# A change to a kernel

A Trainium2 kernel in raw Bass. Each change is traced through the code before it is run; then its result is given, and at the end why.

## The inputs

The reference program's inputs, by name, type and shape:

~~~text
x: float32 [32, 128, 512]
fside_16xSxS_0: float32 [16, 128, 128]
cond_64: float32 [32, 64]
mask_BxS_bk0: bool [32, 128]
mask_BxS_bf1: bool [32, 128]
L0_cond_g_in: float32 [512]
L0_cond_null_attn_bias: float32 [16]
L0_cond_Wq: float32 [512, 1024]
L0_cond_Wkv: float32 [512, 128]
L0_cond_Wo: float32 [1024, 512]
L0_cond_g_out: float32 [512]
L1_cond_g_norm: float32 [512]
L1_cond_Wq: float32 [512, 1024]
L1_cond_Wkv: float32 [512, 128]
L1_cond_q_scale: float32 [64]
L1_cond_k_scale: float32 [64]
L1_cond_null_attn_bias: float32 [16]
L1_cond_w0: float32 [1, 512]
L1_cond_b0: float32 [512]
L1_cond_g0: float32 [512]
L1_cond_w1: float32 [512, 512]
L1_cond_b1: float32 [512]
L1_cond_g1: float32 [512]
L1_cond_w2: float32 [512, 16]
L1_cond_b2: float32 [16]
L1_cond_Wout: float32 [1024, 512]
L1_cond_g_out: float32 [512]
~~~

## The kernel

This version passes the check below. Parts that the changes do not touch are left out, as marked.

~~~python
from contextlib import ExitStack
import concourse.bass as bass
from concourse import mybir
ALU = mybir.AluOpType
ACT = mybir.ActivationFunctionType
AX = mybir.AxisListType
F32 = mybir.dt.float32
F32R = mybir.dt.float32r
I32 = mybir.dt.int32
U8 = mybir.dt.uint8
P = 128
B = 32
D = 512
H = 16
DH = 64
INNER = H * DH
LAYERS = 2
N = LAYERS * B
KC = D // P
OC = INNER // P
QKV = INNER + 2 * DH
HALF = P // 2
LOW = P + 2
UP = HALF + 2
LOWS = 2 * LOW
GW = 2 * LOW + 2 * UP
PW = 2 * P + 2 * HALF
G = 4
HG = H // G
PARTS = [(0, 6), (6, 6), (12, 4)]
EPS = 1e-5
TINY = 1e-24
BIG = 1e38
FIRST, LAST = 3, B - 4
def low_blocks(t):
    return t[:, 0:LOWS].rearrange("p (e j) -> p e j", e=2)
def up_blocks(t):
    return t[:, LOWS:GW].rearrange("p (e j) -> p e j", e=2)
def block_columns(k):
    return (k * LOW, (k + 1) * LOW) if k < 2 else (LOWS + (k - 2) * UP, LOWS + (k - 1) * UP)
def part_columns(p):
    first, count = PARTS[p]
    return first * DH, QKV if p == len(PARTS) - 1 else (first + count) * DH
def count(m, d=0):
    layer, b = m
    return b + (layer * B + 1 + d)
def wait(e, sem, m, d=0, by=1):
    value = count(m, d) * by
    if not (isinstance(value, int) and value <= 0):
        e.wait_ge(sem, value)
def wait_in_layer1(e, sem, m, d=0):
    value = m[1] + (1 + d)
    if not (isinstance(value, int) and value <= 0):
        e.wait_ge(sem, value)
def step_count(at):
    return count(at(3)) if at(3) is not None else count(at(-1), 4)
def is_item(m, layer, b):
    return isinstance(m[1], int) and m == (layer, b)
def opens_layer(m):
    return is_item(m, m[0], 0)
def stream(e, step, between=None):
    def straight(first, last):
        for n in range(first, last):
            if between:
                between(n)
            step(lambda d, n=n: ((n + d) // B, (n + d) % B) if 0 <= n + d < N else None)
    straight(-3, FIRST)
    for layer in range(LAYERS):
        with e.Fori(FIRST, LAST + 1) as i:
            step(lambda d: (layer, i + d))
        straight(layer * B + LAST + 1, (layer + 1) * B + FIRST if layer + 1 < LAYERS else N + 1)
def build(nc, x, bias0, cond, mask0, mask1, g_in, null_bias, wq, wkv, wo, g_out, q_scale, k_scale,
          w0, b0, g0, w1, b1, g1, w2, b2, out):
    x_mid = nc.dram_tensor("x_mid", (B, P, D), F32, kind="Internal").ap()
    table = nc.dram_tensor("bias_table", (H, P, 2 * P), F32, kind="Internal").ap()
    x_of = [x, x_mid]
    out_of = [x_mid, out]
    with ExitStack() as ctx:
        def sb(name, shape, dt=F32):
            return ctx.enter_context(nc.sbuf_tensor(name, shape, dt))
        def psum(name):
            return ctx.enter_context(nc.psum_tensor(name, [P, 512], F32))
        def sem(name):
            return ctx.enter_context(nc.semaphore(name))
        def sems(name, n):
            return [sem(f"{name}{i}") for i in range(n)]
        wq_h = sb("wq_h", [P, KC, QKV], F32R)
        wq_l = sb("wq_l", [P, KC, QKV], F32R)
# ... lines 89 to 91 left out
        wo_raw = sb("wo_raw", [P, OC, D])
        bias = sb("bias", [P, LAYERS, G, GW])
        causal = sb("causal", [P, P])
        causal_low = sb("causal_low", [P, P])
        causal_up = sb("causal_up", [P, HALF])
        mask = sb("mask", [P, LAYERS, B, P], U8)
        g_in_sb = sb("g_in_sb", [P, LAYERS, KC])
        g_out_sb = sb("g_out_sb", [P, LAYERS, D])
        null_bias_sb = sb("null_bias_sb", [P, LAYERS, H])
        null_k = sb("null_k", [P, DH])
        null_k_col = sb("null_k_col", [P, 1])
        qs_col = sb("qs_col", [P, 1])
        ks_col = sb("ks_col", [P, 1])
        null_kn = sb("null_kn", [P, LAYERS])
        null_v = sb("null_v", [P, DH])
        null_v_col = sb("null_v_col", [P, 1])
# ... lines 108 to 124 left out
        var_eps = sb("var_eps", [P, 2])
# ... lines 126 to 184 left out
        net_step = sem("net_step")
# ... lines 186 to 191 left out
        var_eps_done = sem("var_eps_done")
        rstd_done = sem("rstd_done")
# ... lines 194 to 229 left out
        WQ_LOADS = [1, 1, 2]
        SMALL_LOADS = 12 + 2 * LAYERS
        BIAS_LOADS = 8
        ROW_LOADS = 2 * LAYERS
        NET_LOADS = 8
# ... lines 235 to 239 left out
        def _(e):
            def load_wq(layer):
                for p, (first, n) in enumerate(PARTS):
                    cols = slice(first * DH, (first + n) * DH)
                    e.dma_start(wq_raw[:, :, cols], wq[layer][:, cols].rearrange("(c p) n -> p c n", p=P))\
                        .then_inc(wq_loaded[p], 16)
                e.dma_start(wq_raw[:, :, INNER:QKV], wkv[layer].rearrange("(c p) n -> p c n", p=P))\
                    .then_inc(wq_loaded[2], 16)
            def load_wo(layer):
                e.dma_start(wo_raw[:, :, :], wo[layer].rearrange("(c p) n -> p c n", p=P)).then_inc(wo_loaded, 16)
            def row(v):
                return v.rearrange("(a n) -> a n", a=1)
            def small(dst, src, **how):
                e.dma_start(dst, src, **how).then_inc(small_loaded, 16)
# ... lines 254 to 266 left out
            def low_and_up(layer, pair):
                rows = slice(pair * HALF, (pair + 1) * HALF)
                groups = bias[rows, layer, :, :]
                low = groups[:, :, 0:LOWS].rearrange("p g (e j) -> p g e j", e=2)[:, :, :, 2:LOW]
                up = groups[:, :, LOWS:GW].rearrange("p g (e j) -> p g e j", e=2)[:, :, :, 2:UP]
                return low, up
            def load_bias0():
                heads = bias0.rearrange("(g r e) i j -> r i g e j", g=G, r=2)
                for pair in range(2):
                    low, up = low_and_up(0, pair)
                    for k in range(2):
                        e.dma_start(low[:, :, k, :], heads[pair, HALF:P, :, k, :]).then_inc(bias0_loaded, 16)
                        e.dma_start(up[:, :, k, :], heads[pair, 0:HALF, :, k, 0:HALF]).then_inc(bias0_loaded, 16)
            def load_bias1():
                line, head = 2 * P - 1, 2 * P * P
                for pair in range(2):
                    low, up = low_and_up(1, pair)
                    for dst, first, keys in ((low, HALF, P), (up, 0, HALF)):
                        for k in range(2):
                            shifted = bass.AP(table.tensor, (2 * pair + k) * head + first * line + P - 1,
                                              [[line, HALF], [HG * head, G], [1, keys]])
                            e.dma_start(dst[:, :, k, :], shifted).then_inc(bias1_loaded, 16)
            def step(at):
                if (m := at(-1)) is not None:
                    if is_item(m, 0, 0):
                        e.wait_ge(net_step, TABLE)
                    wait(e, x_out_ready, m, -1)
                    e.dma_start(x_res[:, :], x_of[m[0]][m[1]]).then_inc(res_loaded, 16)
                if (m := at(3)) is not None:
                    wait(e, xn_ready, m, -1)
                    if m[0] == 1:
                        e.wait_ge(x_stored, (m[1] + 1) * 16)
                    e.dma_start(x_in[:, :], x_of[m[0]][m[1]]).then_inc(x_loaded, 16)
                if (m := at(-1)) is not None:
                    wait(e, x_out_ready, m)
                    e.dma_start(out_of[m[0]][m[1]], x_out).then_inc(x_stored, 16)
            def between(n):
                if n == -2:
                    load_wq(0)
                if n == -1:
                    load_wo(0)
                    load_bias0()
                    for layer in range(LAYERS):
                        e.dma_start(g_out_sb[:, layer, :], row(g_out[layer]).broadcast_to([P, D])).then_inc(rows_loaded, 16)
                        m = (mask0, mask1)[layer].rearrange("(a b) s -> a b s", a=1)
# ... lines 312 to 327 left out
        def _(e):
# ... lines 329 to 336 left out
            def net_deviation(ve):
                e.wait_ge(net_step, ve)
                e.tensor_tensor(rstd[:, 0:1], var_eps[:, 0:1], minus_half[:, 0:1], ALU.pow).then_inc(net_step, 1)
            net_deviation(VE1)
            def blocks_of(layer, rows):
                groups = bias[rows, layer, :, :]
                return [groups[:, :, 0:LOWS].rearrange("p g (e j) -> p g e j", e=2),
                        groups[:, :, LOWS:GW].rearrange("p g (e j) -> p g e j", e=2)]
            def causal_masks():
# ... lines 346 to 360 left out
            def place_nulls():
                e.memset(mask_row[:, 0:2], 0.0)
                e.wait_ge(small_loaded, 16 * SMALL_LOADS)
                placed = 0
                for layer in range(LAYERS):
                    for blocks in blocks_of(layer, slice(0, P)):
                        last = e.memset(blocks[:, :, :, 1], -BIG)
                last.then_inc(nulls_placed, 1)
                for layer in range(LAYERS):
                    for pair in range(2):
                        rows = slice(pair * HALF, (pair + 1) * HALF)
                        of_pair = null_bias_sb[rows, layer, :].rearrange("p (g r e) -> p r g e", g=G, r=2)
                        for blocks in blocks_of(layer, rows):
# ... lines 374 to 377 left out
            def mask_bias0():
                e.wait_ge(bias0_loaded, 16 * BIAS_LOADS)
                e.wait_ge(causal_ready, 4)
                low, up = blocks_of(0, slice(0, P))
                for blocks, seen, keys in ((low, causal_low, P), (up, causal_up, HALF)):
                    keyed = blocks[:, :, :, 2:2 + keys]
                    for g in range(G):
                        last = e.tensor_tensor(keyed[:, g, :, :], keyed[:, g, :, :],
                                               seen[:, :].unsqueeze(1).broadcast_to([P, 2, keys]), ALU.add)
                last.then_inc(causal_ready, 1)
            def between(n):
                if n == -2:
                    causal_masks()
                    place_nulls()
                if n == -1:
                    for c in range(OC):
                        e.wait_ge(wo_h_ready, c + 1)
                        last = e.tensor_tensor(wo_l[:, c, :], wo_raw[:, c, :], wo_h[:, c, :].bitcast(F32), ALU.subtract)
                    last.then_inc(wo_ready, 2)
                    net_deviation(VE2)
                    mask_bias0()
            def masked_bias(m, g):
                if opens_layer(m):
                    if m[0] == 0:
                        e.wait_ge(causal_ready, 5)
                    else:
                        e.wait_ge(bias1_loaded, 16 * BIAS_LOADS)
                if g < 2:
                    wait(e, mask_ready, m)
                wait(e, s_ready[(g + 2) % G], m, -1 if g < 2 else 0)
                to, of = bias_g[:, g % 2, :], bias[:, m[0], g, :]
                e.tensor_tensor(low_blocks(to), low_blocks(of),
                                mask_row[:, :].unsqueeze(1).broadcast_to([P, 2, LOW]), ALU.add)
                e.tensor_tensor(up_blocks(to), up_blocks(of),
                                mask_row[:, 0:UP].unsqueeze(1).broadcast_to([P, 2, UP]), ALU.add)\
                    .then_inc(bias_ready[g], 1)
            def normalise(m, g):
                wait(e, rden_ready[g], m)
                wait(e, pt_psum[(g + 2) % G], m, -1 if g < 2 else 0)
                of, to, r = p_raw[:, g % 2, :], p_sb[:, g % 2, :], rden[:, HG * g:HG * (g + 1)].unsqueeze(2)
                e.tensor_tensor(to[:, 0:2 * P].rearrange("p (e j) -> p e j", e=2), low_blocks(of)[:, :, 2:LOW],
                                r[:, 0:2, :].broadcast_to([P, 2, P]), ALU.mult)
                e.tensor_tensor(to[:, 2 * P:PW].rearrange("p (e j) -> p e j", e=2), up_blocks(of)[:, :, 2:UP],
                                r[:, 2:4, :].broadcast_to([P, 2, HALF]), ALU.mult).then_inc(p_ready[g], 1)
            def norms(m, p):
                if m[0] == 0:
                    return
                first, n = PARTS[p]
                n += p == 2
                wait_in_layer1(e, q_sum[p], m)
                e.nop(nofuse=True)
                e.tensor_scalar(ssc[:, first:first + n], ss[:, first:first + n], TINY, None, ALU.max)\
                    .then_inc(q_clamp[p], 1)
                wait_in_layer1(e, q_clamp[p], m)
                e.tensor_tensor(rnorm[:, first:first + n], ssc[:, first:first + n], minus_half[:, 0:n], ALU.pow)\
                    .then_inc(q_norm[p], 1)
            def inverse_deviations(at):
                e.wait_ge(var_eps_done, step_count(at))
                e.tensor_tensor(rstd[:, :], var_eps[:, :], minus_half[:, 0:2], ALU.pow).then_inc(rstd_done, 1)
            def step(at):
                def on(d, stage, *which):
                    if at(d) is not None:
                        stage(at(d), *which)
                on(0, masked_bias, 2)
                on(0, normalise, 0)
                on(1, norms, 0)
                on(0, masked_bias, 3)
                on(1, norms, 1)
                on(0, normalise, 1)
                on(1, norms, 2)
                on(0, normalise, 2)
                on(1, masked_bias, 0)
                on(0, normalise, 3)
                on(1, masked_bias, 1)
                inverse_deviations(at)
            stream(e, step, between)
        @block.scalar
        def _(e):
            def net_load(dst, src):
                e.dma_start(dst, src).then_inc(net_loaded, 16)
            def row(v):
                return v.rearrange("(a n) -> a n", a=1).broadcast_to([P, D])
            net_load(w0_b, w0.broadcast_to([P, D]))
            net_load(b0_b, row(b0))
            net_load(g_b[0], row(g0))
            net_load(g_b[1], row(g1))
            net_load(b1_b, row(b1))
            net_load(w1_sb[:, :, :], w1.rearrange("(c p) n -> p c n", p=P))
            net_load(w2_sb[:, :, :], w2.rearrange("(c p) n -> p c n", p=P))
            net_load(b2_col[:, :], b2.rearrange("(h a) -> h a", a=1))
            def net_silu(gain, exp):
                e.wait_ge(net_step, gain)
                e.activation(net_e, net, ACT.Exp, scale=-1.0).then_inc(net_step, 1)
            def net_copy(tp, copy):
                e.wait_ge(net_step, tp)
                e.activation(net_t, bank_t[:, :].rearrange("p (c t) -> p c t", c=KC), ACT.Copy).then_inc(net_step, 1)
            def project_weights(layer, p):
                first, n = PARTS[p]
                lo, hi = first * DH, QKV if p == 2 else (first + n) * DH
                e.wait_ge(wq_loaded[p], 16 * WQ_LOADS[p] * (layer + 1))
                e.wait_ge(small_loaded, 16 * SMALL_LOADS)
                if layer:
                    e.wait_ge(q_psum[p], B)
                for c in range(KC):
                    e.activation(wq_h[:, c, lo:hi], wq_raw[:, c, lo:hi], ACT.Copy, scale=g_in_sb[:, layer, c:c + 1])\
                        .then_inc(wq_h_ready[p], 1)
                if p == 2 and layer == 0:
                    output_weights(0, 0)
                    output_weights(0, 1)
            def output_weights(layer, half):
                e.wait_ge(wo_loaded, 16 * (layer + 1))
                if layer:
                    e.wait_ge(wo_half[half], B)
                for c in range(4 * half, 4 * half + 4):
                    e.activation(wo_h[:, c, :], wo_raw[:, c, :], ACT.Copy).then_inc(wo_h_ready, 1)
            def split_xt(m):
                wait(e, xt_psum, m)
                wait(e, q_psum[2], m, -1)
                e.activation(xt_h[:, :, :], bank_t[:, :].rearrange("p (c t) -> p c t", c=KC), ACT.Copy)\
                    .then_inc(xt_h_ready, 1)
            def q_out(m, p):
                first, n = PARTS[p]
                wait(e, q_psum[p], m)
                if m[0] == 0:
                    wait(e, qt_psum[1], m, -1)
                    e.activation(q_nat[:, first * DH:(first + n) * DH], bank_q[p % 2][:, 0:n * DH], ACT.Copy)\
                        .then_inc(q_done[p] if p < 2 else q_copied, 1)
                else:
                    n += p == 2
                    wait_in_layer1(e, q_sum[(p + 2) % 3], m, 0 if p else -1)
                    e.activation(squares[:, 0:n * DH], bank_q[p % 2][:, 0:n * DH], ACT.Square)\
                        .then_inc(squares_ready[p], 1)
            def split_qt(m, half):
                wait(e, qt_psum[half], m)
                wait(e, s_psum[2 * half + 1], m, -1)
                e.activation(qt_h[:, 2 * half:2 * half + 2, :, :],
                             bank_t[:, :].rearrange("p (g u t) -> p g u t", g=2, u=2),
                             ACT.Copy).then_inc(qt_h_ready[half], 1)
            def split_kt(m):
                wait(e, kt_psum, m)
                wait(e, s_psum[3], m, -1)
                for half in range(2):
                    r = slice(half * DH, (half + 1) * DH)
                    last = e.activation(kt_h[r, half, 2:LOW], bank_t[r, 0:P], ACT.Copy)
                last.then_inc(kt_h_ready, 1)
            def split_v(m):
                wait(e, q_done[2], m)
                wait(e, pv_psum[1], m, -1)
                for half in range(2):
                    e.activation(v_h[:, half, half * DH:(half + 1) * DH], v_raw[:, :], ACT.Copy)
                for half in range(2):
                    r = slice(half * DH, (half + 1) * DH)
                    last = e.activation(v_h[r, 2, r], v_raw[0:HALF, :], ACT.Copy)
                last.then_inc(v_h_ready, 1)
            def exps(m, g):
                wait(e, neg_m_ready[g], m)
                wait(e, p_ready[(g + 2) % G], m, -1 if g < 2 else 0)
                for k in range(HG):
                    h = HG * g + k
                    lo, hi = block_columns(k)
                    last = e.activation(p_raw[:, g % 2, lo:hi], s_sb[:, g % 2, lo:hi], ACT.Exp,
                                        bias=neg_m[:, h:h + 1], accum_out=esum[:, h:h + 1])
                last.then_inc(exp_ready[g], 1)
            def split_pt(m, g):
                wait(e, pt_psum[g], m)
                wait(e, pv_psum[g // 2], m, -1)
                e.activation(pt_h[:, g, :], bank_p[:, 0:PW], ACT.Copy).then_inc(pt_h_ready[g], 1)
            def split_ot(m, half):
                wait(e, pv_psum[half], m)
                wait(e, wo_half[half], m, -1)
                e.activation(ot_h[:, 4 * half:4 * half + 4, :], bank_o[:, :].rearrange("p (c t) -> p c t", c=4),
                             ACT.Identity, bias=null_v_col[:, :]).then_inc(ot_h_ready[half], 1)
            def step(at):
                def on(d, stage, *which):
                    if at(d) is not None:
                        stage(at(d), *which)
                on(1, split_xt)
                on(1, start_weights)
                on(0, exps, 0)
                on(1, q_out, 0)
                on(1, next_weights, 0)
                on(0, exps, 1)
                on(1, q_out, 1)
                on(1, next_weights, 1)
                on(0, exps, 2)
                on(0, split_v)
                on(0, split_pt, 0)
                on(-1, split_ot, 1)
                on(1, q_out, 2)
                on(1, next_weights, 2)
                on(0, start_copy)
                on(1, split_qt, 0)
                on(1, start_exp)
                on(0, exps, 3)
                on(0, split_pt, 1)
                on(-1, next_output, 0)
                on(1, split_qt, 1)
                on(0, split_pt, 2)
                on(1, split_kt)
                on(0, split_ot, 0)
                on(0, split_pt, 3)
                on(-1, next_output, 1)
            def start_weights(m):
                if is_item(m, 0, 0):
                    project_weights(0, 2)
            def start_exp(m):
                if is_item(m, 0, 0):
                    net_silu(GAIN2, EXP2)
            def start_copy(m):
                if is_item(m, 0, 0):
                    net_copy(TP2, TCOPY2)
            def next_output(m, half):
                if is_item(m, 0, B - 1):
                    output_weights(1, half)
            def next_weights(m, p):
                if is_item(m, 0, B - 1):
                    project_weights(1, p)
            net_silu(GAIN1, EXP1)
# ... lines 596 to 600 left out
        def _(e):
# ... lines 602 to 606 left out
            e.wait_ge(small_loaded, 16 * SMALL_LOADS)
            e.tensor_scalar(null_kn[:, 0:1], null_k_col[:, :], DH ** -0.5, None, ALU.mult)
            e.tensor_tensor(ks_col[:, :], ks_col[:, :], qs_col[:, :], ALU.mult)
            e.tensor_tensor(nk_sq[:, :], null_k[:, :], null_k[:, :], ALU.mult).then_inc(nk_step, 1)
# ... lines 611 to 616 left out
            e.wait_ge(nk_step, 3)
            e.tensor_scalar(nk_ss[:, 0:1], nk_ss[:, 1:2], TINY, None, ALU.max).then_inc(nk_step, 1)
            e.wait_ge(consts_ready, 4)
            e.wait_ge(nk_step, 5)
            e.tensor_tensor(null_kn[:, 1:2], ks_col[:, :], nk_ss[:, 1:2], ALU.mult).then_inc(nk_step, 1)
            e.wait_ge(nk_step, 6)
            def project_weights(layer, p):
                first, n = PARTS[p]
                lo, hi = first * DH, QKV if p == 2 else (first + n) * DH
                if layer:
                    e.wait_ge(q_psum[p], B)
                for c in range(KC):
                    e.wait_ge(wq_h_ready[p], KC * layer + c + 1)
                    last = e.scalar_tensor_tensor(out=wq_l[:, c, lo:hi], in0=wq_raw[:, c, lo:hi],
                                                  scalar=g_in_sb[:, layer, c:c + 1],
                                                  in1=wq_h[:, c, lo:hi].bitcast(F32),
                                                  op0=ALU.mult, op1=ALU.subtract)
                last.then_inc(wq_ready[p], 1)
            def output_weights(layer, half):
                for c in range(4 * half, 4 * half + 4):
                    e.wait_ge(wo_h_ready, OC * layer + c + 1)
                    last = e.tensor_tensor(wo_l[:, c, :], wo_raw[:, c, :], wo_h[:, c, :].bitcast(F32), ALU.subtract)
                last.then_inc(wo_ready, 1)
            def net_norm(pre, st, mv, ve, rstd_step, cen, gain, g):
                e.wait_ge(net_step, pre)
                e.bn_stats(moments[:, 0, :], net).then_inc(net_step, 1)
                e.wait_ge(net_step, st)
                e.bn_aggr(mean_var[:, 0, :], moments[:, 0, :]).then_inc(net_step, 1)
                e.wait_ge(net_step, mv)
                e.tensor_scalar(var_eps[:, 0:1], mean_var[:, 0, 1:2], EPS, None, ALU.add).then_inc(net_step, 1)
                e.wait_ge(net_step, rstd_step)
                e.tensor_scalar(net, net, mean_var[:, 0, 0:1], rstd[:, 0:1], ALU.subtract, ALU.mult)\
                    .then_inc(net_step, 1)
                e.wait_ge(net_step, cen)
                e.tensor_tensor(net, net, g, ALU.mult).then_inc(net_step, 1)
            def net_silu(exp, plus, rec, quarters=range(4)):
                if 0 in quarters:
                    e.wait_ge(net_step, exp)
                    e.tensor_scalar(net_e, net_e, 1.0, None, ALU.add).then_inc(net_step, 1)
                    e.wait_ge(net_step, plus)
                for k in quarters:
                    part = net_e[:, k * P:(k + 1) * P]
                    last = e.reciprocal(part, part)
                if 3 in quarters:
                    last.then_inc(net_step, 1)
                    e.wait_ge(net_step, rec)
                    e.tensor_tensor(net, net, net_e, ALU.mult).then_inc(net_step, 1)
            def net_first_layer():
                e.wait_ge(net_loaded, 16 * NET_LOADS)
                e.wait_ge(consts_ready, 4)
                e.tensor_copy(pos[:, :], pos_i[:, :]).then_inc(net_step, 1)
                e.wait_ge(net_step, POS)
                e.scalar_tensor_tensor(out=net, in0=w0_b, scalar=pos[:, :], in1=b0_b, op0=ALU.mult, op1=ALU.add)\
                    .then_inc(net_step, 1)
                net_norm(PRE1, ST1, MV1, VE1, RSTD1, CEN1, GAIN1, g_b[0])
                net_silu(EXP1, PLUS1, REC1)
            def net_second_layer():
                e.wait_ge(net_step, MM1)
                e.tensor_tensor(net, bank_y[:, :], b1_b, ALU.add).then_inc(net_step, 1)
                net_norm(PRE2, ST2, MV2, VE2, RSTD2, CEN2, GAIN2, g_b[1])
            def net_table():
                e.wait_ge(net_step, MM2)
                e.memset(table_sb[:, P:2 * P], -BIG)
                e.tensor_scalar(table_sb[:, 0:P], bank_y[0:H, 0:P], b2_col[:, :], None, ALU.add).then_inc(net_step, 1)
            def x_stats(m):
                wait(e, x_loaded, m, by=16)
                e.bn_stats(moments[:, 0, :], x_in[:, :]).then_inc(x_moments, 1)
            def y_stats(m):
                wait(e, wo_half[1], m)
                e.bn_stats(moments[:, 1, :], bank_y[:, :]).then_inc(y_moments, 1)
            def means_variances(at):
                last = None
                for i, (d, stats) in enumerate(((3, x_moments), (-1, y_moments))):
                    if at(d) is not None:
                        wait(e, stats, at(d))
                        e.nop(nofuse=True)
                        last = e.bn_aggr(mean_var[:, i, :], moments[:, i, :])
                last.then_inc(mean_var_done, 1)
                e.wait_ge(mean_var_done, step_count(at))
                e.tensor_scalar(var_eps[:, :], mean_var[:, :, 1], EPS, None, ALU.add).then_inc(var_eps_done, 1)
            def ln_apply(m):
                wait(e, rstd_done, m)
                wait(e, xt_psum, m, -1)
                e.tensor_scalar(xn[:, :], x_in[:, :], mean_var[:, 0, 0:1], rstd[:, 0:1], ALU.subtract, ALU.mult)\
                    .then_inc(xn_ready, 1)
            def split_xt(m):
                wait(e, xt_h_ready, m)
                e.tensor_tensor(xt_l[:, :, :], bank_t[:, :].rearrange("p (c t) -> p c t", c=KC),
                                xt_h[:, :, :].bitcast(F32), ALU.subtract).then_inc(xt_ready, 1)
            def q_sums(m, p):
                if m[0] == 0:
                    return
                first, n = PARTS[p]
                n += p == 2
                wait_in_layer1(e, squares_ready[p], m)
                e.reduce_sum(ss[:, first:first + n], squares[:, 0:n * DH].rearrange("p (h d) -> p h d", h=n), AX.X)\
                    .then_inc(q_sum[p], 1)
            def q_scale_out(m, p):
                first, n = PARTS[p]
                bank = bank_q[p % 2]
# ... lines 717 to 725 left out
                if p < 2:
                    return
                k0, v0 = n * DH, (n + 1) * DH
                k2 = bank[:, k0:v0].unsqueeze(1).broadcast_to([P, 2, DH])
                wait(e, kt_psum, m, -1)
                if m[0] == 0:
                    wait(e, q_copied, m)
                    e.tensor_scalar(k_nat[:, :, :], k2, DH ** -0.5, None, ALU.mult)
                else:
                    e.scalar_tensor_tensor(out=k_nat[:, :, :], in0=k2, scalar=rnorm[:, H:H + 1],
                                           in1=k_mul[:, :].unsqueeze(1).broadcast_to([P, 2, DH]),
# ... lines 737 to 739 left out
            def split_qt(m, half):
                wait(e, qt_h_ready[half], m)
                gs = slice(2 * half, 2 * half + 2)
                e.tensor_tensor(qt_l[:, gs, :, :], bank_t[:, :].rearrange("p (g u t) -> p g u t", g=2, u=2),
                                qt_h[:, gs, :, :].bitcast(F32), ALU.subtract).then_inc(qt_ready[half], 1)
            def split_kt(m):
                wait(e, kt_h_ready, m)
                for half in range(2):
                    r = slice(half * DH, (half + 1) * DH)
                    last = e.tensor_tensor(kt_l[r, half, 2:LOW], bank_t[r, 0:P], kt_h[r, half, 2:LOW].bitcast(F32),
                                           ALU.subtract)
                if opens_layer(m):
                    null_key(m[0])
                else:
                    last.then_inc(kt_ready, 1)
            def null_key(layer):
                for half in range(2):
                    r = slice(half * DH, (half + 1) * DH)
                    last = e.tensor_copy(kt_h[r, half, 0:1], null_kn[r, layer:layer + 1])
                last.then_inc(nk_step, 1)
                e.wait_ge(nk_step, 7 + layer)
                for half in range(2):
                    r = slice(half * DH, (half + 1) * DH)
                    last = e.tensor_tensor(kt_l[r, half, 0:1], null_kn[r, layer:layer + 1],
                                           kt_h[r, half, 0:1].bitcast(F32), ALU.subtract)
                last.then_inc(kt_ready, 1)
            def split_v(m):
                wait(e, v_h_ready, m)
                for half in range(2):
                    r = slice(half * DH, (half + 1) * DH)
                    e.tensor_tensor(v_l[:, half, r], v_raw[:, :], v_h[:, half, r].bitcast(F32), ALU.subtract)
                for half in range(2):
                    r = slice(half * DH, (half + 1) * DH)
                    last = e.tensor_tensor(v_l[r, 2, r], v_raw[0:HALF, :], v_h[0:HALF, 0, 0:DH].bitcast(F32),
                                           ALU.subtract)
                last.then_inc(v_ready, 1)
            def take_mask(m):
                if opens_layer(m):
                    e.wait_ge(rows_loaded, 16 * ROW_LOADS)
                wait(e, bias_ready[3], m, -1)
                e.tensor_scalar(mask_row[:, 2:LOW], mask[:, m[0], m[1], :], -1.0, BIG, ALU.add, ALU.mult)\
                    .then_inc(mask_ready, 1)
            def scores(m, g):
                hs = slice(HG * g, HG * (g + 1))
                wait(e, s_psum[g], m)
                wait(e, bias_ready[g], m)
                wait(e, exp_ready[(g + 2) % G], m, -1 if g < 2 else 0)
                e.tensor_tensor(s_sb[:, g % 2, :], bank_s[g % 2][:, 0:GW], bias_g[:, g % 2, :], ALU.add)\
                    .then_inc(s_ready[g], 1)
                wait(e, s_ready[g], m)
                e.reduce_max(neg_m[:, HG * g:HG * g + 2], low_blocks(s_sb[:, g % 2, :]), AX.X, negate=True)
                e.reduce_max(neg_m[:, HG * g + 2:HG * g + 4], up_blocks(s_sb[:, g % 2, :]), AX.X, negate=True)\
                    .then_inc(neg_m_ready[g], 1)
            def sums(m, g):
                hs = slice(HG * g, HG * (g + 1))
                wait(e, exp_ready[g], m)
                e.reciprocal(rden[:, hs], esum[:, hs]).then_inc(rden_ready[g], 1)
            def split_pt(m, g):
                wait(e, pt_h_ready[g], m)
                e.tensor_tensor(pt_l[:, g, :], bank_p[:, 0:PW], pt_h[:, g, :].bitcast(F32), ALU.subtract)\
                    .then_inc(pt_ready[g], 1)
            def split_ot(m, half):
                cs = slice(4 * half, 4 * half + 4)
                wait(e, ot_h_ready[half], m)
                e.scalar_tensor_tensor(out=ot_l[:, cs, :], in0=bank_o[:, :].rearrange("p (c t) -> p c t", c=4),
                                       scalar=null_v_col[:, :], in1=ot_h[:, cs, :].bitcast(F32),
                                       op0=ALU.add, op1=ALU.subtract).then_inc(ot_ready[half], 1)
            def y_center(m):
                wait(e, mean_var_done, m, 4)
                e.scalar_tensor_tensor(out=y_t, in0=bank_y[:, :], scalar=mean_var[:, 1, 0:1], in1=g_out_sb[:, m[0], :],
                                       op0=ALU.subtract, op1=ALU.mult).then_inc(y_out_of_psum, 1)
            def y_finish(m):
                wait(e, rstd_done, m, 4)
                wait(e, y_out_of_psum, m)
                wait(e, res_loaded, m, by=16)
                wait(e, x_stored, m, -1, by=16)
                e.scalar_tensor_tensor(out=x_out, in0=y_t, scalar=rstd[:, 1:2], in1=x_res[:, :],
                                       op0=ALU.mult, op1=ALU.add).then_inc(x_out_ready, 1)
            def step(at):
                def on(d, stage, *which):
                    if at(d) is not None:
                        stage(at(d), *which)
                on(1, split_xt)
                on(0, scores, 0)
                on(2, ln_apply)
                on(2, start_first_part)
                on(1, start_weights)
                on(0, scores, 1)
                on(0, sums, 0)
                on(1, q_sums, 0)
                on(0, scores, 2)
                on(0, sums, 1)
                on(1, q_scale_out, 0)
                on(1, next_weights, 0)
                on(1, q_sums, 1)
                on(0, scores, 3)
                on(1, q_scale_out, 1)
                on(1, next_weights, 1)
                on(0, split_v)
                on(1, q_sums, 2)
                on(0, split_pt, 0)
                on(0, sums, 2)
                on(-1, split_ot, 1)
                on(0, start_table)
                on(1, split_qt, 0)
                on(1, start_silu, [0])
                on(1, q_scale_out, 2)
                on(1, next_weights, 2)
                on(0, split_pt, 1)
                on(-1, next_output, 0)
                on(0, sums, 3)
                on(1, take_mask)
                on(3, x_stats)
                on(1, split_qt, 1)
                on(1, start_silu, [1])
                on(0, split_pt, 2)
                on(-1, y_stats)
                on(1, split_kt)
                on(1, start_silu, [2, 3])
                means_variances(at)
                on(0, split_ot, 0)
                on(-1, y_center)
                on(0, split_pt, 3)
                on(-1, next_output, 1)
                on(-1, y_finish)
            def start_first_part(m):
                if is_item(m, 0, 0):
                    project_weights(0, 0)
            def start_weights(m):
                if is_item(m, 0, 0):
                    project_weights(0, 2)
                    net_second_layer()
            def start_silu(m, quarters):
                if is_item(m, 0, 0):
                    net_silu(EXP2, PLUS2, REC2, quarters)
            def start_table(m):
                if is_item(m, 0, 0):
                    net_table()
            def next_output(m, half):
                if is_item(m, 0, B - 1):
                    output_weights(1, half)
            def next_weights(m, p):
                if is_item(m, 0, B - 1):
                    project_weights(1, p)
            def between(n):
                if n == -1:
                    project_weights(0, 1)
# ... lines 887 to 889 left out
        def _(e):
            e.wait_ge(consts_ready, 4)
            def product(out, passes):
                for k, (a, b) in enumerate(passes):
                    last = e.matmul(out, a, b, start=(k == 0), stop=(k == len(passes) - 1))
                return last
            def net_transposes(silu, tp):
                e.wait_ge(net_step, silu)
                for c in range(KC):
                    last = e.transpose(bank_t[:, c * P:(c + 1) * P], net[:, c * P:(c + 1) * P], ident[:, :])
                last.then_inc(net_step, 1)
            net_transposes(SILU1, TP1)
            def start_product(m):
                if is_item(m, 0, 0):
                    e.wait_ge(net_step, TCOPY1)
                    product(bank_y[:, :], [(net_t[:, c, :], w1_sb[:, c, :]) for c in range(KC)]).then_inc(net_step, 1)
            def start_table(m):
                if is_item(m, 0, 0):
                    wait(e, xt_ready, m, 1)
                    net_transposes(SILU2, TP2)
                    e.wait_ge(net_step, TCOPY2)
                    product(bank_y[0:H, 0:P], [(w2_sb[:, c, :], net_t[:, c, :]) for c in range(KC)])\
                        .then_inc(net_step, 1)
            def transpose_x(m):
                wait(e, xn_ready, m)
                if opens_layer(m) and m[0] == 0:
                    e.wait_ge(net_step, TCOPY1)
                else:
                    wait(e, kt_ready, m, -1)
                for c in range(KC):
                    last = e.transpose(bank_t[:, c * P:(c + 1) * P], xn[:, c * P:(c + 1) * P], ident[:, :])
                last.then_inc(xt_psum, 1)
            def project(m, p):
# ... lines 923 to 928 left out
                elif p == 1:
                    wait(e, q_done[1], m, -1)
                else:
                    wait(e, q_done[0], m)
                passes = []
# ... lines 934 to 937 left out
            def transpose_q(m, half):
                if half == 0:
                    wait(e, q_done[0], m)
                    wait(e, q_done[1], m)
                    wait(e, xt_ready, m)
                else:
                    wait(e, q_done[2], m)
                    wait(e, qt_ready[0], m)
# ... lines 946 to 950 left out
            def transpose_k(m):
                wait(e, qt_ready[1], m)
                e.transpose(bank_t[:, 0:P], k_nat[:, :, :].rearrange("p a d -> p (a d)"), ident[:, :])\
                    .then_inc(kt_psum, 1)
            def scores(m, g):
                if g % 2 == 0:
                    wait(e, qt_ready[g // 2], m)
                if g == 0:
                    wait(e, kt_ready, m)
                wait(e, s_ready[(g + 2) % G], m, -1 if g < 2 else 0)
                for u, cols, seen in ((1, slice(0, LOWS), LOW), (0, slice(LOWS, GW), UP)):
                    qh, ql = (t[:, g, u, :] for t in (qt_h, qt_l))
                    kh, kl = (t[:, :, 0:seen] for t in (kt_h, kt_l))
                    out = bank_s[g % 2][:, cols].rearrange("p (e j) -> p e j", e=2)
                    last = product(out, [(qh, kh), (qh, kl), (ql, kh)])
                last.then_inc(s_psum[g], 1)
            def transpose_p(m, g):
                wait(e, p_ready[g], m)
                wait(e, pt_ready[(g + 3) % G], m, -1 if g == 0 else 0)
                for k in range(PW // P):
                    cols = slice(k * P, (k + 1) * P)
                    last = e.transpose(bank_p[:, cols], p_sb[:, g % 2, cols], ident[:, :])
                last.then_inc(pt_psum[g], 1)
            def attend(m, half):
                wait(e, pt_ready[2 * half + 1], m)
                if half == 0:
                    wait(e, v_ready, m)
                wait(e, ot_ready[1 - half], m, -1 if half == 0 else 0)
                gs = slice(2 * half, 2 * half + 2)
                o = bank_o[:, :].rearrange("p (g r u i) -> p g r u i", g=2, r=2, u=2)
                def passes(k):
                    cols = slice(k * P, (k + 1) * P)
                    blocks = [t[:, gs, cols].rearrange("p g (r i) -> p g r i", r=2) for t in (pt_h, pt_l)]
                    vh, vl = (t[:, k, :] for t in (v_h, v_l))
                    return [(vh, blocks[0]), (vl, blocks[0]), (vh, blocks[1])]
                product(o[:, :, :, 0, :], passes(2))
                product(o[:, :, :, 1, :], passes(0) + passes(1)).then_inc(pv_psum[half], 1)
            def output(m, c0, c1):
                if opens_layer(m) and c0 % 4 == 0:
                    e.wait_ge(wo_ready, 2 * m[0] + c0 // 4 + 1)
                if is_item(m, 0, 0) and c0 == 0:
                    e.wait_ge(net_step, TABLE)
                if c0 == 0:
                    wait(e, y_out_of_psum, m, -1)
                if c0 % 4 == 0:
                    wait(e, ot_ready[c0 // 4], m)
                for c in range(c0, c1):
                    for k, (a, b) in enumerate(((ot_h, wo_h), (ot_h, wo_l), (ot_l, wo_h))):
                        last = e.matmul(bank_y[:, :], a[:, c, :], b[:, c, :], start=(c == 0 and k == 0),
                                        stop=(c == OC - 1 and k == 2))
                if c1 % 4 == 0:
                    last.then_inc(wo_half[c1 // 4 - 1], 1)
            def step(at):
                def on(d, stage, *which):
                    if at(d) is not None:
                        stage(at(d), *which)
                on(0, scores, 0)
                on(1, transpose_x)
                on(1, start_product)
                on(0, scores, 1)
                on(-1, attend, 1)
                on(-1, output, 0, 2)
                on(1, project, 0)
                on(0, scores, 2)
                on(1, project, 1)
                on(0, transpose_p, 0)
                on(0, scores, 3)
                on(1, project, 2)
                on(0, start_table)
                on(1, transpose_q, 0)
                on(-1, output, 2, 4)
                on(0, transpose_p, 1)
                on(-1, output, 4, 6)
                on(1, transpose_q, 1)
                on(0, transpose_p, 2)
                on(0, attend, 0)
                on(-1, output, 6, 8)
                on(1, transpose_k)
                on(0, transpose_p, 3)
            stream(e, step)
_INS = ["x", "fside_16xSxS_0", "cond_64", "mask_BxS_bk0", "mask_BxS_bf1",
        "L0_cond_g_in", "L0_cond_null_attn_bias", "L0_cond_Wq", "L0_cond_Wkv", "L0_cond_Wo", "L0_cond_g_out",
        "L1_cond_g_norm", "L1_cond_Wq", "L1_cond_Wkv", "L1_cond_q_scale", "L1_cond_k_scale",
        "L1_cond_null_attn_bias", "L1_cond_w0", "L1_cond_b0", "L1_cond_g0", "L1_cond_w1", "L1_cond_b1",
        "L1_cond_g1", "L1_cond_w2", "L1_cond_b2", "L1_cond_Wout", "L1_cond_g_out"]
def kernel(**inputs):
    import numpy as _np
    import concourse.bacc as _bacc
    from concourse import mybir as _mybir
    from concourse.bass_utils import run_bass_kernel_spmd as _run
    nc = _bacc.Bacc("TRN2", target_bir_lowering=False, num_devices=1)
    arrays, a = {}, {}
    for name in _INS:
        v = _np.ascontiguousarray(inputs[name])
        arrays[f"in_{name}"] = v
        a[name] = nc.dram_tensor(f"in_{name}", v.shape, _mybir.dt.from_np(v.dtype), kind="ExternalInput").ap()
    out = nc.dram_tensor("out_x", (B, P, D), F32, kind="ExternalOutput").ap()
# ... lines 1048 to 1054 left out
    r = _run(nc, [arrays], core_ids=[0])
    return r.results[0]["out_x"]
~~~

## The check

Each version is built for the chip and then run in the instruction-level simulator with its race detector on. The run must end, and the outputs must be finite and agree with the reference within bounds. A version can fail by a data race, a semaphore race, a deadlock, NaN or inf, wrong values, a read of memory that it has not written, or a refusal by the build. The simulator fills memory that was never written with NaN and refuses most reads of bytes that still belong to an earlier tile.

## Change 1, to the kernel above

~~~diff
--- before.py
+++ after.py
@@ -68,7 +68,7 @@
     for layer in range(LAYERS):
         with e.Fori(FIRST, LAST + 1) as i:
             step(lambda d: (layer, i + d))
-        straight(layer * B + LAST + 1, (layer + 1) * B + FIRST if layer + 1 < LAYERS else N + 1)
+        straight(layer * B + LAST + 1, (layer + 1) * B + FIRST if layer + 1 < LAYERS else N + 2)
 def build(nc, x, bias0, cond, mask0, mask1, g_in, null_bias, wq, wkv, wo, g_out, q_scale, k_scale,
           w0, b0, g0, w1, b1, g1, w2, b2, out):
     x_mid = nc.dram_tensor("x_mid", (B, P, D), F32, kind="Internal").ap()
@@ -402,7 +402,7 @@
                         e.wait_ge(causal_ready, 5)
                     else:
                         e.wait_ge(bias1_loaded, 16 * BIAS_LOADS)
-                if g < 2:
+                if g == 1:
                     wait(e, mask_ready, m)
                 wait(e, s_ready[(g + 2) % G], m, -1 if g < 2 else 0)
                 to, of = bias_g[:, g % 2, :], bias[:, m[0], g, :]
@@ -432,24 +432,26 @@
                 e.tensor_tensor(rnorm[:, first:first + n], ssc[:, first:first + n], minus_half[:, 0:n], ALU.pow)\
                     .then_inc(q_norm[p], 1)
             def inverse_deviations(at):
+                if at(3) is None and at(-1) is None:
+                    return
                 e.wait_ge(var_eps_done, step_count(at))
                 e.tensor_tensor(rstd[:, :], var_eps[:, :], minus_half[:, 0:2], ALU.pow).then_inc(rstd_done, 1)
             def step(at):
                 def on(d, stage, *which):
                     if at(d) is not None:
                         stage(at(d), *which)
-                on(0, masked_bias, 2)
+                on(0, masked_bias, 3)
                 on(0, normalise, 0)
                 on(1, norms, 0)
-                on(0, masked_bias, 3)
                 on(1, norms, 1)
                 on(0, normalise, 1)
                 on(1, norms, 2)
                 on(0, normalise, 2)
-                on(1, masked_bias, 0)
                 on(0, normalise, 3)
                 on(1, masked_bias, 1)
+                on(1, masked_bias, 0)
                 inverse_deviations(at)
+                on(1, masked_bias, 2)
             stream(e, step, between)
         @block.scalar
         def _(e):
@@ -556,15 +558,15 @@
                 on(0, exps, 0)
                 on(1, q_out, 0)
                 on(1, next_weights, 0)
+                on(0, split_v)
                 on(0, exps, 1)
                 on(1, q_out, 1)
                 on(1, next_weights, 1)
                 on(0, exps, 2)
-                on(0, split_v)
                 on(0, split_pt, 0)
-                on(-1, split_ot, 1)
                 on(1, q_out, 2)
                 on(1, next_weights, 2)
+                on(-1, split_ot, 1)
                 on(0, start_copy)
                 on(1, split_qt, 0)
                 on(1, start_exp)
@@ -685,6 +687,8 @@
                 wait(e, wo_half[1], m)
                 e.bn_stats(moments[:, 1, :], bank_y[:, :]).then_inc(y_moments, 1)
             def means_variances(at):
+                if at(3) is None and at(-1) is None:
+                    return
                 last = None
                 for i, (d, stats) in enumerate(((3, x_moments), (-1, y_moments))):
                     if at(d) is not None:
@@ -780,12 +784,12 @@
                 e.tensor_scalar(mask_row[:, 2:LOW], mask[:, m[0], m[1], :], -1.0, BIG, ALU.add, ALU.mult)\
                     .then_inc(mask_ready, 1)
             def scores(m, g):
-                hs = slice(HG * g, HG * (g + 1))
                 wait(e, s_psum[g], m)
                 wait(e, bias_ready[g], m)
                 wait(e, exp_ready[(g + 2) % G], m, -1 if g < 2 else 0)
                 e.tensor_tensor(s_sb[:, g % 2, :], bank_s[g % 2][:, 0:GW], bias_g[:, g % 2, :], ALU.add)\
                     .then_inc(s_ready[g], 1)
+            def maxima(m, g):
                 wait(e, s_ready[g], m)
                 e.reduce_max(neg_m[:, HG * g:HG * g + 2], low_blocks(s_sb[:, g % 2, :]), AX.X, negate=True)
                 e.reduce_max(neg_m[:, HG * g + 2:HG * g + 4], up_blocks(s_sb[:, g % 2, :]), AX.X, negate=True)\
@@ -820,36 +824,42 @@
                     if at(d) is not None:
                         stage(at(d), *which)
                 on(1, split_xt)
+                on(1, start_weights)
                 on(0, scores, 0)
-                on(2, ln_apply)
-                on(2, start_first_part)
-                on(1, start_weights)
+                on(0, maxima, 0)
                 on(0, scores, 1)
+                on(-2, y_center)
+                on(0, maxima, 1)
                 on(0, sums, 0)
                 on(1, q_sums, 0)
                 on(0, scores, 2)
-                on(0, sums, 1)
+                on(0, split_v)
+                on(0, maxima, 2)
                 on(1, q_scale_out, 0)
                 on(1, next_weights, 0)
                 on(1, q_sums, 1)
+                on(-2, y_finish)
                 on(0, scores, 3)
+                on(2, ln_apply)
+                on(2, start_first_part)
+                on(0, sums, 1)
+                on(1, take_mask)
                 on(1, q_scale_out, 1)
                 on(1, next_weights, 1)
-                on(0, split_v)
                 on(1, q_sums, 2)
+                on(0, sums, 2)
+                on(0, maxima, 3)
                 on(0, split_pt, 0)
-                on(0, sums, 2)
                 on(-1, split_ot, 1)
                 on(0, start_table)
+                on(1, q_scale_out, 2)
+                on(1, next_weights, 2)
                 on(1, split_qt, 0)
                 on(1, start_silu, [0])
-                on(1, q_scale_out, 2)
-                on(1, next_weights, 2)
                 on(0, split_pt, 1)
                 on(-1, next_output, 0)
+                on(3, x_stats)
                 on(0, sums, 3)
-                on(1, take_mask)
-                on(3, x_stats)
                 on(1, split_qt, 1)
                 on(1, start_silu, [1])
                 on(0, split_pt, 2)
@@ -858,10 +868,8 @@
                 on(1, start_silu, [2, 3])
                 means_variances(at)
                 on(0, split_ot, 0)
-                on(-1, y_center)
                 on(0, split_pt, 3)
                 on(-1, next_output, 1)
-                on(-1, y_finish)
             def start_first_part(m):
                 if is_item(m, 0, 0):
                     project_weights(0, 0)
@@ -1004,12 +1012,11 @@
                 def on(d, stage, *which):
                     if at(d) is not None:
                         stage(at(d), *which)
-                on(0, scores, 0)
                 on(1, transpose_x)
                 on(1, start_product)
+                on(0, scores, 0)
                 on(0, scores, 1)
                 on(-1, attend, 1)
-                on(-1, output, 0, 2)
                 on(1, project, 0)
                 on(0, scores, 2)
                 on(1, project, 1)
@@ -1017,15 +1024,16 @@
                 on(0, scores, 3)
                 on(1, project, 2)
                 on(0, start_table)
+                on(-1, output, 0, 2)
                 on(1, transpose_q, 0)
                 on(-1, output, 2, 4)
                 on(0, transpose_p, 1)
                 on(-1, output, 4, 6)
                 on(1, transpose_q, 1)
                 on(0, transpose_p, 2)
-                on(0, attend, 0)
                 on(-1, output, 6, 8)
                 on(1, transpose_k)
+                on(0, attend, 0)
                 on(0, transpose_p, 3)
             stream(e, step)
 _INS = ["x", "fside_16xSxS_0", "cond_64", "mask_BxS_bk0", "mask_BxS_bf1",
~~~

### Trace

1. The hunks in order.
- `stream` ends at N + 2, so there is one more step, n = 65, on every engine that uses it.
- `masked_bias`: `mask_ready` is waited on for g == 1 only.
- `inverse_deviations` gains an early return. The pool step now has bias 3 first, and 1, 0, 2 (item n+1) at the end; buffers `bias_g`, `mask_row`.
- Scalar step: `split_v` moves before `exps 1`, and `split_ot(-1, 1)` after `q_out 2`.
- `means_variances` gains the same early return.
- `scores` is split into `scores` and `maxima`, touching `s_sb` and `neg_m`.
- Vector step: `start_weights` comes directly after `split_xt`, `ln_apply` comes after `scores 3`, and `y_center` and `y_finish` run at d = -2. `split_v`, `sums`, `take_mask`, `x_stats` and `q_scale_out 2` also move.
- Tensor step: `transpose_x` before `scores 0`, `output 0,2` later, `attend 0` after `transpose_k`.

2. The tail. The last steps are n = 64 and n = 65. At 64, at(-1) = item 63, and `step_count` gives count(63, 4) = 68; 64 + 4 = 68 increments exist. At 65 both at(3) and at(-1) are None, so both early returns fire on both engines. at(-2) = 63 still runs `y_center` and `y_finish`. In the loops i runs 3..28, so i - 2 ≥ 1. The counts agree.

3. Does the later y tail read overwritten statistics? For item m, `mean_var[:, 1, :]` is written in step m+1. `y_center` in step m+2 precedes that step's `means_variances` on the same queue. The wait `wait(e, mean_var_done, m, 4)` needs m+5, which is the increment of step m+1. `rstd[:, 1:2]` is rewritten only after `var_eps_done` of step m+2, issued behind `y_finish`. `bank_y` is guarded by `wait(e, y_out_of_psum, m, -1)` in `output`. These hold.

4. Does the sync queue lock up? In its step m+1 it waits for `x_out_ready` of m, now given in vector step m+2 by `y_finish`. That position is ahead of `ln_apply(m+4)` and `x_stats(m+5)`. The load of x_in item m+5 follows on sync, needing `xn_ready` of m+4, and `x_stats` comes after `ln_apply`. `res_loaded` of m was issued before the blocking wait. There is no cycle.

5. The pool order. `masked_bias 1` of n+1 waits for `mask_ready`, and 0, 2 and 3 follow it on that queue, so one wait covers the four. Slot 1 goes 1 then 3, guarded by `s_ready[3]` of n and `s_ready[1]`; slot 0 goes 0 then 2, guarded by `s_ready[2]` of n and `s_ready[0]` of n+1. `take_mask` waits for `bias_ready[3]` of n, whose instruction is the last reader of the old row. Bias 2 of n+1 blocks pool until vector's `scores 0` of step n+1. That needs `bias_ready[0]`, already issued, `s_psum[0]`, and `exp_ready[2]` of n, whose `exps 2` needs `p_ready[0]` of n, already issued. No cycle appears.

6. `maxima`. `scores 2` rewrites `s_sb` slot 0 after `exp_ready[0]`, which comes after `neg_m_ready[0]` from `maxima 0`, earlier in the queue. `maxima 3` is before `sums 3`, which needs `exps 3`. Closed.

7. Scalar and tensor moves. `split_v` waits for `pv_psum[1]` of n-1; `attend(-1, 1)` follows tensor's `scores 1` and does not need `exps 1` of n. `output 4,6` needs `ot_ready[1]` of n-1, given after vector's `split_pt 0`, which needs `transpose_p 0`, earlier on the tensor queue. `attend 0` still precedes `transpose_p 3`, and scalar's `split_kt`, `split_ot 0`, `split_pt 3` follow the tensor order. These close. `project`, `q_scale_out` and `transpose_q` are partly left out and are not guessed at.

8. `start_weights` against `ln_apply`. `start_weights` acts on `is_item(m, 0, 0)` at d = 1, that is n = -1, and does `project_weights(0, 2)` and `net_second_layer()`. At n = -1 `ln_apply` is given at(2) = (0, 1). Before the change the order was `ln_apply(0,1)`, then `start_weights`. Now it is `split_xt`, `start_weights`, ..., `ln_apply`. Do they share memory?

9. `net_second_layer` calls `net_norm(PRE2, ...)`, which does `e.bn_aggr(mean_var[:, 0, :], moments[:, 0, :])` and writes `var_eps[:, 0:1]`. Pool answers in `net_deviation(VE2)` with `e.tensor_tensor(rstd[:, 0:1], var_eps[:, 0:1], ...)`. `ln_apply` computes `x_in` minus `mean_var[:, 0, 0:1]` times `rstd[:, 0:1]`. The columns are the same ones.

10. By hand. Vector step -3 makes the statistics of item 0; step -2 runs `ln_apply(0,0)` and then makes item 1's mean in `mean_var[:, 0, :]`, and pool makes item 1's `rstd[:, 0]`, `rstd_done` = 2. Step -1 on vector: `split_xt(0,0)`, then `net_second_layer` replaces `mean_var[:, 0, :]` with the mean of the small network's hidden row, and waits at `rstd_step` for pool, so `rstd[:, 0]` holds the network's value. Then `ln_apply((0,1))` waits `rstd_done` ≥ count((0,1)) = 2, already met, and reads the network's mean and rstd. `x_stats` of item 2 comes later in this step and does not restore item 1's figures.

11. Could this show as a race or hang instead? Pool's write of `rstd[:, 0]` is ordered before the read by `e.wait_ge(net_step, rstd_step)` on vector. `mean_var` is written and read on the vector queue, with waits on `net_step` between. Pool's `net_deviation(VE2)` in `between(-1)` waits for `wo_h_ready`, fed by scalar after `split_xt(0,0)`, and none of that needs `xn` of item 1. So it runs through, ordered.

12. Effect. For item 1 of layer 0, xn = (x - mean_net) * rstd_net per row: finite, since EPS is added, but wrongly shifted and scaled. It feeds q, k and v; the printed layer 0 path has no q or k norm (`norms` returns). Attention weights and values change, and the error goes to `x_mid[1]` and to output item 1.

13. Weighing. The y tail, mask wait, bias slots and queue orders close on their waits. The certain fault on every schedule is the statistics of item 1 overwritten by the network's second norm before `ln_apply` reads them, through ordered accesses with finite results. The forecast is that the run ends and one item of the batch disagrees with the reference.

Verdict before the run: it gives wrong values (chance of passing: 4 in 100).

### Result

The version failed with a data race.

~~~text
RaceCondition: Single-core race (core 0)
WRITE(var_eps) without proper synchronization with prior op READ(var_eps) which is Pool instruction #34, but this WRITE is only synchronized with Pool instructions through #12.
Prior Instruction I-301 :  PL TensorTensor wait:S[var_eps_done]>=2 out=[dt.float32@rstd_set:[[2, 128], [1, 2]]] in=[dt.float32@var_eps_set:[[2, 128], [1, 2]], dt.float32@minus_half_set:[[8, 128], [1, 2]]] op=AluOpType.pow  update:S[rstd_done]++1
Current Instruction I-2075 : DVE TensorScalarPtr wait:S[net_step]>=18 out=[dt.float32@var_eps_set:[[2, 128], [1, 1]]] in=[dt.float32@mean_var_set+1:[[4, 128], [1, 1]], 0.00001] op0=AluOpType.add reverse0=False op1=AluOpType.bypass reverse1=False apply_transpose=False is_tensor_scalar_addr=False is_scalar_tensor_tensor=False is_tensor_tensor_scan=False negate_second_output=False  update:S[net_step]++1
~~~

## Trying a fix

The DVE write of `var_eps[:, 0:1]` is the `EPS` add in `net_norm`, called by `net_second_layer`; its own wait is `net_step` >= 18. The prior read is Pool #34, `inverse_deviations` of step -2, waiting `var_eps_done` >= 2 and giving `rstd_done` 2. DVE knows Pool only through #12. Before the change, `ln_apply` of (0, 1) waited for `rstd_done` >= 2 ahead of `start_weights`, which ordered this write. The change put `start_weights` ahead of it. Step 11 checked `rstd` and `mean_var` but not `var_eps`; steps 9 and 10 correctly found that item 1's statistics are lost. A repair that leaves these buffers shared must supply the Pool wait and also preserve those statistics, so a bare wait is insufficient. Moving only `start_weights` behind `ln_apply` does both and leaves `ln_apply` after `scores 3`.

~~~diff
--- before.py
+++ after.py
@@ -825,5 +825,4 @@
                         stage(at(d), *which)
                 on(1, split_xt)
-                on(1, start_weights)
                 on(0, scores, 0)
                 on(0, maxima, 0)
@@ -843,4 +842,5 @@
                 on(2, ln_apply)
                 on(2, start_first_part)
+                on(1, start_weights)
                 on(0, sums, 1)
                 on(1, take_mask)
~~~

At n = -1 `ln_apply` now waits for Pool's second `rstd_done` and reads item 1's figures before the network reuses `moments`, `mean_var`, `var_eps` and `rstd`. The d = 0 and d = -2 stages are absent there, and `start_weights` still precedes `q_scale_out 2`. The new risk is that left-out lines of `q_scale_out 0` need part 2 or the network, which is unlikely. A race elsewhere in the reordered steps could have been hidden, but the printed waits close. Chance of passing: 87 in 100.

The patched version passed the check.

The run confirms that the patched version passes; it was not run on a chip. The patch cures the fault: `ln_apply` again supplies the wait and reads item 1's statistics first. It gives up one reorder, `start_weights` directly behind `split_xt`, so `project_weights(0, 2)` follows `ln_apply` again too, and now also `q_scale_out 0`. Moving only `net_second_layer` out of it would keep the early `project_weights(0, 2)`. The forecast's risk about `q_scale_out` guessed at left-out lines. The other hunks were not tested alone.

## Why change 1 failed

The deciding rule comes from the message: a write must be synchronized with the other engine's earlier read of the same bytes. Before the change, `wait(e, rstd_done, m)` in `ln_apply` stood ahead of `start_weights` and covered the write of `var_eps`.

A chip would be harmed (not run): by the code alone, `ln_apply` of item 1 reads the network's mean and deviation on every schedule. The reported race adds no harm of its own to that: a late read by Pool could spoil only item 1's `rstd[:, 0:1]`, which `net_deviation(VE2)` overwrites on the same queue before `ln_apply` reads it. The Trainium skill's architecture page also states that engines synchronize only through semaphores.

The trace in hindsight. Step 11 went wrong. It asked "Could this show as a race or hang instead?" and, for a race, tested only the write of `rstd[:, 0]` and the `mean_var` accesses. It never tested `var_eps[:, 0:1]`, though step 9 had named its write. Step 10 noted Pool's `rstd_done` = 2 ahead of vector's overwrite, but vector had not waited on it by then. The wait at `rstd_step` comes after the write. Listing the waits between Pool's read of `var_eps` and vector's next write would have shown the gap.

Step 13 carried the error on: it called the accesses ordered and forecast that the run ends with wrong values, where the run stopped at the race.

Steps 8 to 10 located the right move, and the overwritten statistics of item 1 in steps 9 to 12 are a real second fault by the code. No run showed it, because the race was met first.

To carry over. When a stage is moved ahead of another on one queue, list the semaphore waits it no longer follows, and check every buffer it reads or writes against the other engines' accesses that those waits had covered (its writes against their reads and writes, its reads against their writes, and in PSUM its reads also against their reads in the same bank and quadrant), not only the values it leaves behind.
